# A change to a kernel

A Trainium2 kernel in raw Bass. Each change is traced through the code before it is run; then its result is given, and at the end why.

## The inputs

From the reference program:

~~~python
kernel_name = 'mk_flamingo_gated_d4_seqx_r8_5a6b1c'
~~~

The reference program's inputs, by name, type and shape:

~~~text
x: float32 [8, 56, 256]
ctx_2048: float32 [8, 1500, 256]
mask_BxS2_ik0: int32 [8, 1500]
mask_BxS2_bf1: bool [8, 1500]
g_xattn: float32 [4]
g_ffn: float32 [4]
L0_xattn_Wq: float32 [256, 256]
L0_xattn_bq: float32 [256]
L0_xattn_Wk: float32 [256, 256]
L0_xattn_bk: float32 [256]
L0_xattn_Wv: float32 [256, 256]
L0_xattn_bv: float32 [256]
L0_xattn_Wo: float32 [256, 256]
L0_xattn_bo: float32 [256]
L0_xattn_ln_gamma: float32 [256]
L0_xattn_ln_beta: float32 [256]
L0_xattn_residual_scale: float32 []
L0_ffn_w_gate_router: float32 [8, 256]
L0_ffn_w_gate_proj: float32 [8, 96, 256]
L0_ffn_w_up_proj: float32 [8, 96, 256]
L0_ffn_w_down_proj: float32 [8, 256, 96]
L1_xattn_Wq: float32 [256, 256]
L1_xattn_Wk: float32 [256, 64]
L1_xattn_Wv: float32 [256, 64]
L1_xattn_Wo: float32 [256, 256]
L1_ffn_gate_w: float32 [32, 256]
L1_ffn_Wg: float32 [32, 96, 256]
L1_ffn_Wu: float32 [32, 96, 256]
L1_ffn_Wd: float32 [32, 256, 96]
L2_xattn_Wq: float32 [256, 256]
L2_xattn_Wg: float32 [256, 256]
L2_xattn_bg: float32 [256]
L2_xattn_Wkv: float32 [512, 256]
L2_xattn_Wo: float32 [256, 256]
L2_ffn_W_router: float32 [256, 8]
L2_ffn_We_gate: float32 [8, 256, 176]
L2_ffn_We_up: float32 [8, 256, 176]
L2_ffn_We_down: float32 [8, 176, 256]
L2_ffn_Ws_gate: float32 [256, 352]
L2_ffn_Ws_up: float32 [256, 352]
L2_ffn_Ws_down: float32 [352, 256]
L3_xattn_Wq: float32 [256, 256]
L3_xattn_bq: float32 [256]
L3_xattn_Wkv: float32 [256, 512]
L3_xattn_bkv: float32 [512]
L3_xattn_Wp: float32 [256, 256]
L3_xattn_bp: float32 [256]
L3_ffn_wa: float32 [256, 16]
L3_ffn_rg: float32 [16, 256, 128]
L3_ffn_rgb: float32 [16, 128]
L3_ffn_rw1: float32 [16, 256, 128]
L3_ffn_rb1: float32 [16, 128]
L3_ffn_rw2: float32 [16, 128, 256]
L3_ffn_rb2: float32 [16, 256]
L3_ffn_sg: float32 [2, 256, 128]
L3_ffn_sgb: float32 [2, 128]
L3_ffn_sw1: float32 [2, 256, 128]
L3_ffn_sb1: float32 [2, 128]
L3_ffn_sw2: float32 [2, 128, 256]
L3_ffn_sb2: float32 [2, 256]
~~~

## The kernel

This version passes the check below. Parts that the changes do not touch are left out, as marked.

~~~python
import math
import numpy as np
import concourse.bass as bass
from concourse import mybir
from contextlib import ExitStack
FP32 = mybir.dt.float32
BF16 = mybir.dt.bfloat16
U32 = mybir.dt.uint32
I32 = mybir.dt.int32
U8 = mybir.dt.uint8
ALU = mybir.AluOpType
ACT = mybir.ActivationFunctionType
X_AXIS = mybir.AxisListType.X
XY_AXES = mybir.AxisListType.XY
B, S, D = 8, 56, 256
N_TOK = B * S
TT, NT = 112, 4
T = 1500
# ... lines 19 to 26 left out
class Stage:
# ... lines 28 to 33 left out
    def sem(self, name):
        self.semaphores.append(self.stack.enter_context(self.nc.semaphore(f"{self.name}_{name}")))
        return self.semaphores[-1]
    def sems(self, name, n):
        return [self.sem(f"{name}{k}") for k in range(n)]
# ... lines 39 to 59 left out
def in_order(engine, sem, start=0):
    count = [start]
    def link(instruction):
        count[0] += 1
        instruction.then_inc(sem, 1)
        engine.wait_ge(sem, count[0])
        return count[0]
    return link
# ... lines 68 to 92 left out
def norm_stage(P, k):
    nc = P.nc
    with Stage(nc, f"norm{k}") as st:
# ... lines 96 to 102 left out
        xn_ready, turned_done = st.sem("xn_ready"), st.sems("turned_done", KT)
        block = st.block()
        @block.vector
        def _(dve):
            link = in_order(dve, dve_step)
# ... lines 108 to 132 left out
def ffn_stage(P, k, E, n, F, routing, weight_e, biased=False):
    nc, dram = P.nc, P.dram
    with Stage(nc, f"ffn{k}") as st:
# ... lines 136 to 163 left out
        w_loaded, act_ready, gate_done = st.sems("w_loaded", 2), st.sems("act_ready", 2), st.sems("gate_done", 2)
        up_done, h_ready = st.sems("up_done", 2), st.sems("h_ready", 2)
        down_done, acc_done = st.sems("down_done", 2), st.sems("acc_done", 2)
# ... lines 167 to 221 left out
        def _(act):
# ... lines 223 to 225 left out
            elif routing == "sigmoid":
# ... lines 227 to 240 left out
        def _(dve):
            link = in_order(dve, dve_step)
# ... lines 243 to 253 left out
            else:
# ... lines 255 to 270 left out
                elif routing == "sigmoid":
# ... lines 272 to 330 left out
def xattn0_stage(P):
    nc, dram = P.nc, P.dram
    HH = 8
    with Stage(nc, "xa0") as st:
# ... lines 335 to 337 left out
        mask_i = st.sb("mask_i", [KP, B * KN], I32)
        keep = st.sb("keep", [KP, B * KN])
# ... lines 340 to 343 left out
        ctxT = [st.sb(f"ctxT{s}", [128, KT, T]) for s in range(2)]
        kT = [st.sb(f"kT{s}", [128, 2, T]) for s in range(2)]
# ... lines 346 to 351 left out
        num, den, rden, unit = (st.sb(n, [128, S]) for n in ("num", "den", "rden", "unit"))
# ... lines 353 to 359 left out
        loaded, ctx_loaded = st.sem("loaded"), st.sems("ctx_loaded", 2)
        q_done, q_ready = st.sem("q_done"), st.sem("q_ready")
        proj_done, proj_free = st.sems("proj_done", 2), st.sems("proj_free", 2)
        qblk_ready, att_done = st.sems("qblk_ready", 2), st.sems("att_done", 2)
        score_done, clip_done = st.sems("score_done", 3), st.sems("clip_done", 3)
        exp_done, pv_done, acc_done = st.sems("exp_done", 3), st.sems("pv_done", 3), st.sems("acc_done", 3)
        den_done, taken = st.sem("den_done"), st.sems("taken", 2)
        dve_step, scale_ready = st.sem("dve_step"), st.sems("scale_ready", 2)
# ... lines 368 to 376 left out
        def _(sp):
# ... lines 378 to 382 left out
            with sp.Fori(0, B // 2) as i:
# ... lines 384 to 388 left out
        def _(pe):
# ... lines 390 to 396 left out
            with pe.Fori(0, B // 2) as i:
                for s in range(2):
# ... lines 399 to 414 left out
                    def weigh(m):
# ... lines 416 to 431 left out
                    for m in range(M):
# ... lines 433 to 437 left out
                        if m >= 2:
                            weigh(m - 2)
                        if m == KN + 4:
                            total(0)
                    weigh(M - 2)
                    weigh(M - 1)
                    total(1)
            pe.wait_ge(taken[1], B + 1)
# ... lines 446 to 451 left out
        def _(pool):
            nc.gpsimd.memset(zeros[:], 0.0).then_inc(zeros_ready, 1)
            pool.wait_ge(zeros_ready, 1)
            with pool.Fori(0, B // 2) as i:
# ... lines 456 to 478 left out
        def _(act):
# ... lines 480 to 483 left out
            with act.Fori(0, B // 2) as i:
# ... lines 485 to 504 left out
        def _(dve):
            link = in_order(dve, dve_step)
# ... lines 507 to 509 left out
            with dve.Fori(0, B // 2) as i:
                for s in range(2):
# ... lines 512 to 520 left out
                    def take(h):
# ... lines 522 to 534 left out
                        done(nc.vector.tensor_reduce(den[:], den_m[:].rearrange("p a q -> p q a"), X_AXIS, ALU.add))
                        done(nc.vector.tensor_reduce(num[:], num_m[:].rearrange("p a q -> p q a"), X_AXIS, ALU.add))
                        done(nc.vector.reciprocal(rden[:], den[:]))
                        done(nc.vector.tensor_tensor(unit[:], den[:], rden[:], ALU.mult))
# ... lines 539 to 550 left out
            link = in_order(dve, dve_step, 2 + 9 * 2 * B)
# ... lines 552 to 568 left out
def xattn1_stage(P):
    nc, dram = P.nc, P.dram
    G, HG, GD = 4, 4, 64
    R, NR = 128, 7
    KA = GD + 3
    with Stage(nc, "xa1") as st:
# ... lines 575 to 579 left out
        ctxT = [st.sb(f"ctxT{s}", [128, KT, T]) for s in range(2)]
        kA = [st.sb(f"kA{s}", [KA, T]) for s in range(2)]
        v = [st.sb(f"v{s}", [KP, KN, GD]) for s in range(2)]
        qA = [st.sb(f"qA{s}", [KA, G, HG, S]) for s in range(2)]
        keep = [st.sb(f"keep{s}", [GD + 1, T], U8) for s in range(2)]
        probs = [st.sb(f"probs{r}", [R, T]) for r in range(2)]
        probsT = [st.sb(f"probsT{r}", [KP, KN, R]) for r in range(2)]
        negmax, den, rden = st.sb("negmax", [R, NR]), st.sb("den", [R, NR]), st.sb("rden", [R, NR])
        num_m = st.sb("num_m", [GD, G, HG, S])
        score_ps = st.ps("score", [128, 3, 512])
        turn_ps = [st.ps(f"turn{r}", [128, 512]) for r in range(2)]
        pv_ps = st.ps("pv", [GD, 1024])
        proj_ps = st.ps("proj", [128, 512])
        loaded, ctx_loaded, keep_loaded = st.sem("loaded"), st.sems("ctx_loaded", 2), st.sems("keep_loaded", 2)
        q_done, q_ready = st.sem("q_done"), st.sem("q_ready")
        proj_done, proj_free = st.sem("proj_done"), st.sem("proj_free")
        qA_ready, mask_ready, pv_done = st.sems("qA_ready", 2), st.sems("mask_ready", 2), st.sems("pv_done", 2)
        score_done, max_done, exp_done, norm_done = (st.sem("score_done"), st.sem("max_done"), st.sem("exp_done"),
                                                     st.sem("norm_done"))
        turn_done, turn_free = st.sems("turn_done", 2), st.sems("turn_free", 2)
# ... lines 600 to 607 left out
        def _(sp):
# ... lines 609 to 615 left out
            with sp.Fori(0, B // 2) as i:
# ... lines 617 to 622 left out
        def _(pe):
# ... lines 624 to 632 left out
            with pe.Fori(0, B // 2) as i:
# ... lines 634 to 685 left out
            pe.wait_ge(taken, B + 1)
# ... lines 687 to 692 left out
        def _(pool):
            with pool.Fori(0, B // 2) as i:
# ... lines 695 to 703 left out
        def _(act):
# ... lines 705 to 707 left out
            with act.Fori(0, B // 2) as i:
                for s in range(2):
# ... lines 710 to 723 left out
                    for r in range(NR):
                        act.wait_ge(max_done, NR * b + r + 1)
                        nc.scalar.activation(probs[r % 2][:], score_ps[:, :, 0:KC], ACT.Exp, bias=negmax[:, r:r + 1],
                                             accum_out=den[:, r:r + 1]).then_inc(exp_done, 1)
# ... lines 728 to 731 left out
        def _(dve):
# ... lines 733 to 740 left out
            with dve.Fori(0, B // 2) as i:
                for s in range(2):
# ... lines 743 to 747 left out
                    for r in range(NR):
# ... lines 749 to 755 left out
                        nc.vector.reciprocal(rden[:, r:r + 1], den[:, r:r + 1]).then_inc(dve_step, 1)
# ... lines 757 to 772 left out
def xattn2_stage(P):
    nc, dram = P.nc, P.dram
    with Stage(nc, "xa2") as st:
# ... lines 776 to 781 left out
        ctxT = [st.sb(f"ctxT{s}", [128, KT, T]) for s in range(2)]
# ... lines 783 to 791 left out
        loaded, ctx_loaded = st.sem("loaded"), st.sems("ctx_loaded", 2)
        q_done, q_low, q_exp, gate_done, gate_ready = (st.sem("q_done"), st.sem("q_low"), st.sem("q_exp"),
                                                       st.sem("gate_done"), st.sem("gate_ready"))
        kv_done, low_done, relu_done, exp_done = (st.sems(n, RING) for n in ("kv_done", "low_done", "relu_done", "exp_done"))
        fk_done, used = st.sems("fk_done", RING), st.sems("used", RING)
        v_done = st.sems("v_done", RING)
        sum_done, sum_read, out_done, out_read = st.sems("sum_done", 2), st.sem("sum_read"), st.sem("out_done"), st.sem("out_read")
# ... lines 799 to 804 left out
        def _(sp):
# ... lines 806 to 809 left out
            with sp.Fori(0, B // 2) as i:
# ... lines 811 to 815 left out
        def _(pe):
# ... lines 817 to 825 left out
            with pe.Fori(0, B // 2) as i:
# ... lines 827 to 860 left out
            pe.wait_ge(out_read, B + 1)
# ... lines 862 to 867 left out
        def _(act):
# ... lines 869 to 875 left out
            with act.Fori(0, B // 2) as i:
# ... lines 877 to 886 left out
        def _(dve):
# ... lines 888 to 898 left out
            with dve.Fori(0, B // 2) as i:
# ... lines 900 to 937 left out
def xattn3_stage(P):
    nc = P.nc
    P.kT_dram = nc.dram_tensor("k_parts", (3, D, B, T), BF16).ap()
    P.qT_dram = nc.dram_tensor("q_parts", (3, D, N_TOK), BF16).ap()
    with Stage(nc, "xa3") as keep:
        values = keep.sb("values", [128, B * KN * D])
        P.v32 = values[0:KP].rearrange("p (n d) -> p n d", d=D)
        halves = values[0:KP].bitcast(BF16).rearrange("p (a n) -> p a n", a=4)
        P.v8 = values[0:KP].bitcast(BF16)[:, 0:B * KN * D].rearrange("p (n d) -> p n d", d=D)
# ... lines 947 to 955 left out
def xattn3_keys(P):
    nc, dram = P.nc, P.dram
    KE = KP + 1
    with Stage(nc, "xa3k") as st:
        wkv, bkv = st.sb("wkv", [128, KT, 2 * D]), st.sb("bkv", [128, 2 * D])
        ident16 = st.sb("ident16", [128, 128], BF16)
        ctxT = [st.sb(f"ctxT{s}", [128, KT, T]) for s in range(2)]
# ... lines 963 to 967 left out
        turned = [st.sb(f"turned{h}", [128, T], BF16) for h in range(2)]
# ... lines 969 to 971 left out
        turn_ps = [st.ps(f"turn{h}", [128, 2, 1024], BF16) for h in range(2)]
        loaded, ctx_loaded, ident_ready = st.sem("loaded"), st.sems("ctx_loaded", 2), st.sem("ident_ready")
        kv_done, kv_read = st.sems("kv_done", RING), st.sems("kv_read", RING)
        dve_step, ints_ready, khat_done = st.sem("dve_step"), st.sem("ints_ready"), st.sem("khat_done")
        part_done, rest_done = st.sems("part_done", 3), st.sems("rest_done", 2)
        turn_done, copied, stored = st.sems("turn_done", 2), st.sems("copied", 2), st.sems("stored", 2)
# ... lines 978 to 983 left out
        def steps(engine, batch):
            with engine.Fori(0, B // 2 - 1) as i:
                for s in range(2):
                    batch(2 * i + s, s, 2)
            batch(B - 2, 0, 1)
            batch(B - 1, 1, 0)
        @block.sync
        def _(sp):
# ... lines 992 to 1003 left out
            with sp.Fori(0, B // 2 - 1) as i:
# ... lines 1005 to 1008 left out
            for b in range(B - 2, B):
                store(b)
            for h in range(2):
                sp.wait_ge(stored[h], 16 * 3 * B + 1)
        @block.tensor
        def _(pe):
# ... lines 1015 to 1022 left out
            def turn(b, x):
# ... lines 1024 to 1030 left out
            def batch(b, s, more):
                turns = {5: 0, 9: 1, 11: 2}
                for n in range(KN):
                    if n + RING < KN:
                        if more:
                            project(b + 1, 1 - s, n + RING)
                    elif more == 2:
                        project(b + 2, s, n + RING - KN)
                    if n in turns:
                        turn(b, turns[n])
# ... lines 1041 to 1048 left out
        def _(pool):
# ... lines 1050 to 1052 left out
            def batch(b, s, more):
                pool.wait_ge(part_done[1], b + 1)
                nc.gpsimd.tensor_tensor(kb[s][:], kb[s][:], part[1][:], ALU.subtract).then_inc(rest_done[1], 1)
                if more:
                    khat(b + 1, 1 - s)
            khat(0, 0)
            steps(pool, batch)
        @block.scalar
        def _(act):
            def batch(b, s, more):
                for x, source in enumerate((khat_done, rest_done[0], rest_done[1])):
                    act.wait_ge(source, b + 1)
                    nc.scalar.activation(part[x][:], kb[s][:], ACT.Copy).then_inc(part_done[x], 1)
                    for h in range(2):
                        act.wait_ge(turn_done[h], 3 * b + x + 1)
                        act.wait_ge(stored[h], 16 * (3 * b + x) + 1)
                        nc.scalar.activation(turned[h][:].rearrange("p (a n t) -> p a n t", a=2, n=6),
                                             turn_ps[h][:, :, 0:6 * KE].rearrange("p a (n t) -> p a n t", t=KE)[:, :, :, 0:KP], ACT.Copy)\
                            .then_inc(copied[h], 1)
            steps(act, batch)
        @block.vector
        def _(dve):
            def read(b, s, n):
                dve.wait_ge(kv_done[n % RING], RU * b + n // RING + 1)
                nc.vector.tensor_tensor(kb[s][:, n, :], kv_ps[n % RING][0:KP, 0:D], bkv[0:KP, 0:D], ALU.add)
                nc.vector.tensor_tensor(P.v32[:, bass.ds(b * KN + n, 1), :].rearrange("p o d -> p (o d)"),
                                        kv_ps[n % RING][0:KP, D:2 * D], bkv[0:KP, D:2 * D], ALU.add)\
                    .then_inc(kv_read[n % RING], 1)
            def quantise(b, s, after_another):
                dve.wait_ge(kv_read[RING - 1], RU * b + RU + 1)
                count = [0]
                def done(ins):
                    count[0] += 1
                    ins.then_inc(dve_step, 1)
                    dve.wait_ge(dve_step, 6 * b + count[0] + 1)
                done(nc.vector.tensor_reduce(scale[s][:].rearrange("p n h -> p (n h)"), by_head(kb[s][:]), X_AXIS, ALU.max,
                                             apply_absolute_value=True))
                done(nc.vector.tensor_scalar(scale[s][:], scale[s][:], 1.0 / 127.0, 1e-8, ALU.mult, ALU.max))
                done(nc.vector.reciprocal(inv[s][:], scale[s][:]))
                if after_another:
                    dve.wait_ge(khat_done, b)
                done(nc.vector.tensor_tensor(by_head(ints[:]), by_head(kb[s][:]), wide(inv[s][:]), ALU.mult))
                nc.vector.tensor_scalar(ints[:], ints[:], ROUND, -ROUND, ALU.add, ALU.add).then_inc(ints_ready, 1)
                largest(b, done)
            def largest(b, done):
                done(nc.vector.tensor_reduce(vmax_b[:], P.v32[:, bass.ds(b * KN, KN), :].rearrange("p n d -> p d n"), X_AXIS, ALU.max,
                                             apply_absolute_value=True))
                done(nc.vector.tensor_tensor(P.vmax[:], P.vmax[:], vmax_b[:], ALU.max))
            def batch(b, s, more):
                if more:
                    dve.wait_ge(part_done[2], b + 1)
                for n in range(KN):
                    if more:
                        read(b + 1, 1 - s, n)
                    if n == 7:
                        dve.wait_ge(part_done[0], b + 1)
                        nc.vector.tensor_tensor(kb[s][:], kb[s][:], part[0][:], ALU.subtract).then_inc(rest_done[0], 1)
                if more:
                    quantise(b + 1, 1 - s, True)
            dve.wait_ge(loaded, 32)
            nc.vector.tensor_copy(ident16[:], P.ident[:]).then_inc(ident_ready, 1)
            nc.vector.memset(P.vmax[:], 0.0).then_inc(dve_step, 1)
            for n in range(KN):
                read(0, 0, n)
            quantise(0, 0, False)
            steps(dve, batch)
def xattn3_values_queries(P):
    nc, dram = P.nc, P.dram
    with Stage(nc, "xa3q") as st:
        wq, bq = st.sb("wq", [128, KT, D]), st.sb("bq", [128, D])
        vscaled = [st.sb(f"vscaled{r}", [KP, KN, D]) for r in range(2)]
        vinv, vdiag = st.sb("vinv", [128, 2]), st.sb("vdiag", [128, 2, 128])
        vinv_row = st.sb("vinv_row", [KP, D])
        q, qi, = st.sb("q", [TT, NT, D]), st.sb("qi", [TT, NT, D])
        scale, inv = st.sb("scale", [TT, NT, H]), st.sb("inv", [TT, NT, H])
        part = [st.sb(f"part{x}", [TT, NT, D], BF16) for x in range(3)]
        ident16 = st.sb("ident16", [128, 128], BF16)
        partT = st.sb("partT", [128, 3, 2, N_TOK], BF16)
        q_ps = st.ps("q_ps", [128, NT, D])
        vt_ps, row_ps = st.ps("vt", [128, 512]), st.ps("row", [128, 512])
        turn_ps = [st.ps(f"turn{r}", [128, 1024], BF16) for r in range(2)]
        loaded, q_done, vt_done = st.sem("loaded"), st.sem("q_done"), st.sem("vt_done")
# ... lines 1135 to 1141 stand in the diff
                if b > first:
                    engine.wait_ge(rounded_v[r], b - first)
                engine.tensor_tensor(vscaled[r][:], P.v32[:, b * KN:(b + 1) * KN, :],
                                     vinv_row[:].unsqueeze(1).broadcast_to([KP, KN, D]), ALU.mult).then_inc(scaled_v[r], 1)
                engine.wait_ge(scaled_v[r], b - first + 1)
                if r:
                    engine.wait_ge(scaled_v[0], b // 2 + 1)
                engine.tensor_scalar(P.v8[:, b * KN:(b + 1) * KN, :], vscaled[r][:], ROUND, -ROUND, ALU.add, ALU.add).then_inc(rounded_v[r], 1)
        @block.sync
        def _(sp):
            sp.dma_start(wq[:], dram["x3_wq"].rearrange("(c p) n -> p c n", p=128)).then_inc(loaded, 16)
            sp.dma_start(bq[:], dram["x3_bq"]).then_inc(loaded, 16)
            for x in range(3):
                sp.wait_ge(copied, 2 * x + 2)
                sp.dma_start(P.qT_dram[x].rearrange("(h p) t -> p h t", p=128), partT[:, x]).then_inc(stored, 16)
            sp.wait_ge(stored, 48)
        @block.tensor
        def _(pe):
            load_wait(pe, loaded, 2)
            for j in range(NT):
                for c in range(KT):
                    last = nc.tensor.matmul(q_ps[0:TT, j, :], P.xnT[:, c, j * TT:(j + 1) * TT], wq[:, c, :],
                                            start=(c == 0), stop=(c == KT - 1))
            last.then_inc(q_done, 1)
            pe.wait_ge(parts_done, 1)
            for x in range(3):
                for h in range(2):
                    k = 2 * x + h
                    if k >= 2:
                        pe.wait_ge(copied, k - 1)
                    for j in range(NT):
                        last = nc.tensor.transpose(turn_ps[k % 2][:, j * TT:(j + 1) * TT], part[x][:, j, h * 128:(h + 1) * 128],
                                                   ident16[0:TT, 0:TT])
                    last.then_inc(turn_done, 1)
            for h in range(2):
                last = nc.tensor.transpose(vt_ps[:, h * KP:(h + 1) * KP], P.vmax[:, h * 128:(h + 1) * 128], P.ident[0:KP, 0:KP])
            last.then_inc(vt_done, 1)
            pe.wait_ge(diag_done, 1)
            for h in range(2):
                last = nc.tensor.matmul(row_ps[0:KP, h * 128:(h + 1) * 128], P.ones[:, 0:KP], vdiag[:, h, :], start=True, stop=True)
            last.then_inc(row_done, 1)
        @block.scalar
        def _(act):
            for k in range(6):
                act.wait_ge(turn_done, k + 1)
                nc.scalar.activation(partT[:, k // 2, k % 2, :], turn_ps[k % 2][:, 0:N_TOK], ACT.Copy).then_inc(copied, 1)
        @block.vector
        def _(dve):
            link = in_order(dve, dve_step)
            load_wait(dve, loaded, 2)
            nc.vector.tensor_copy(ident16[:], P.ident[:])
            dve.wait_ge(q_done, 1)
            link(nc.vector.tensor_tensor(q[:], q_ps[0:TT], bq[0:TT, :].unsqueeze(1).broadcast_to([TT, NT, D]), ALU.add))
            link(nc.vector.tensor_scalar(q[:], q[:], 0.25, None, ALU.mult))
            def groups(t):
                return t.rearrange("p j (h e) -> p (j h) e", e=HD)
            def wide(t):
                return t.rearrange("p j h -> p (j h)").unsqueeze(2).broadcast_to([TT, NT * H, HD])
            link(nc.vector.tensor_reduce(scale[:].rearrange("p j h -> p (j h)"), groups(q[:]), X_AXIS, ALU.max, apply_absolute_value=True))
            link(nc.vector.tensor_scalar(scale[:], scale[:], 1.0 / 127.0, 1e-8, ALU.mult, ALU.max))
            link(nc.vector.reciprocal(inv[:], scale[:]))
            link(nc.vector.tensor_tensor(groups(qi[:]), groups(q[:]), wide(inv[:]), ALU.mult))
            link(nc.vector.tensor_scalar(qi[:], qi[:], ROUND, -ROUND, ALU.add, ALU.add))
            link(nc.vector.tensor_tensor(groups(q[:]), groups(qi[:]), wide(scale[:]), ALU.mult))
            for x in range(2):
                link(nc.vector.tensor_copy(part[x][:], q[:]))
                link(nc.vector.tensor_tensor(q[:], q[:], part[x][:], ALU.subtract))
            nc.vector.tensor_copy(part[2][:], q[:]).then_inc(parts_done, 1)
            dve.wait_ge(vt_done, 1)
            link(nc.vector.tensor_reduce(P.v_scale[:], vt_ps[:, 0:2 * KP].rearrange("p (h t) -> p h t", h=2), X_AXIS, ALU.max))
            link(nc.vector.tensor_scalar(P.v_scale[:], P.v_scale[:], 1.0 / 127.0, 1e-8, ALU.mult, ALU.max))
            link(nc.vector.reciprocal(vinv[:], P.v_scale[:]))
            for h in range(2):
                last = nc.vector.tensor_scalar(vdiag[:, h, :], P.ident[:], vinv[:, h:h + 1], None, ALU.mult)
            last.then_inc(diag_done, 1)
            dve.wait_ge(row_done, 1)
            nc.vector.tensor_copy(vinv_row[:], row_ps[0:KP, 0:D]).then_inc(inv_ready, 1)
            dve.wait_ge(inv_ready, 1)
            quantise(nc.vector, 0, 0, VB)
        @block.gpsimd
        def _(pool):
            pool.wait_ge(inv_ready, 1)
            quantise(nc.gpsimd, 1, VB, B)
def attend_order(*streams):
    return [(name, k) for _, name, k in sorted((first + k * step, name, k) for name, count, first, step in streams for k in range(count))]
def xattn3_attend(P):
    nc, dram = P.nc, P.dram
    NK = B * KN
    CHUNK = 2 * KC
    NC = B * T // CHUNK
    NA = NT * NC
    NG = NK // 3
    PER_A, PER_G = NA // 2, NG // 2
    QUARTERS = 4
# ... lines 1236 to 1246 stand in the diff
        qB = [st.sb(f"qB{s}", [128, N_TOK], BF16) for s in range(2)]
        vpad = P.vpad
        zeros, ones16 = st.sb("zeros", [KP, N_TOK], BF16), st.sb("ones16", [KP, HD], BF16)
        ident16 = st.sb("ident16", [128, 128], BF16)
        e = [st.sb(f"e{r}", [KP, 3, N_TOK]) for r in range(2)]
        r8 = [st.sb(f"r8{r}", [KP, 3, N_TOK], BF16) for r in range(2)]
        negmax, esum = ([st.sb(f"{n}{s}", [TT, NT, NC]) for s in range(2)] for n in ("negmax", "esum"))
        diff, corr = st.sb("diff", [TT, NT, NC]), st.sb("corr", [TT, NT, NC])
        negm, m_rest = st.sb("negm", [TT, NT]), st.sb("m_rest", [TT, NT])
        m_parts = st.sb("m_parts", [TT, NT, MROWS], BF16)
        den, rden_h = st.sb("den", [TT, NT]), st.sb("rden_h", [TT, NT])
        ln255 = st.sb("ln255", [128, 1])
        first_ps = [st.ps(f"first{p}", [128, 2, 512]) for p in range(2)]
# ... lines 1260 to 1266 stand in the diff
        keys_scored, keys_exp = st.sem("keys_scored"), st.sem("keys_exp")
        split_done, mT_done, m_ready = st.sem("split_done"), st.sem("mT_done"), st.sem("m_ready")
        diff_done, corr_done = st.sem("diff_done"), st.sem("corr_done")
        round_done, pv_done = st.sems("round_done", 2), st.sems("pv_done", 2)
        dve_step, half_done, half_read = st.sem("dve_step"), st.sem("half_done"), st.sem("half_read")
        pool_step = st.sem("pool_step")
        st.start_at_one(first_summed, keys_exp, round_done, pv_done)
        block = st.block()
        @block.sync
        def _(sp):
            def load_queries(t, loaded, row):
                for g in range(6):
                    sp.dma_start(t[g * HD:(g + 1) * HD, :], P.qT_dram[Q_PART[g], bass.ds(row, HD), :]).then_inc(loaded, 16)
            def load_keys(s, quarter, row):
                b0, nb = quarter * B // QUARTERS, B // QUARTERS
                for g in range(6):
                    sp.dma_start(kS[s][g * HD:(g + 1) * HD, b0 * T:(b0 + nb) * T].rearrange("p (b t) -> p b t", b=nb),
                                 P.kT_dram[K_PART[g], bass.ds(row, HD), b0:b0 + nb, :]).then_inc(k_loaded[s][quarter], 16)
            for s in range(2):
                load_queries(qA[s], qA_loaded[s], s * HD)
                for quarter in range(QUARTERS):
                    load_keys(s, quarter, s * HD)
                load_queries(qB[s], qB_loaded[s], s * HD)
            with sp.Fori(0, H // 2 - 1) as i:
                for s in range(2):
                    h = 2 * i + s
                    sp.wait_ge(first_scored[1], PER_A * h + PER_A)
                    load_queries(qA[s], qA_loaded[s], (h + 2) * HD)
                    for quarter in range(QUARTERS):
                        sp.wait_ge(keys_scored, NG * h + GQ * (quarter + 1))
                        load_keys(s, quarter, (h + 2) * HD)
                    load_queries(qB[s], qB_loaded[s], (h + 2) * HD)
        @block.gpsimd
# ... lines 1300 to 1305 stand in the diff
            for s in range(2):
                nc.gpsimd.tensor_tensor(vpad[s][:, :, s * HD:(s + 1) * HD], P.v8[:, :, s * HD:(s + 1) * HD], ones_wide, ALU.mult)\
                    .then_inc(vpad_ready[s], 1)
            with pool.Fori(0, H // 2 - 1) as i:
                for s in range(2):
                    h = 2 * i + s
                    pool.wait_ge(pv_done[1], PER_G * h + PER_G + 1)
                    nc.gpsimd.tensor_tensor(vpad[s][:, :, bass.ds(i % 4 * (2 * HD) + s * HD, HD)], P.v8[:, :, 0:HD], P.v8[:, :, 0:HD],
                                            ALU.subtract).then_inc(pool_step, 1)
                    pool.wait_ge(pool_step, 3 + h + 1)
                    nc.gpsimd.tensor_tensor(vpad[s][:, :, bass.ds((i + 1) % 4 * (2 * HD) + s * HD, HD)], P.v8[:, :, bass.ds((h + 2) * HD, HD)],
                                            ones_wide, ALU.mult).then_inc(vpad_ready[s], 1)
        @block.tensor
        def _(pe):
            def first(h, s, hs, a):
                p, c, j = a % 2, a // NT, a % NT
                if a == 0:
                    pe.wait_ge(qA_loaded[s], 96 * hs + 96)
                if a % (NA // QUARTERS) == 0:
                    pe.wait_ge(k_loaded[s][a // (NA // QUARTERS)], 96 * hs + 96)
                pe.wait_ge(first_summed[p], PER_A * h + a // 2 + 1)
                for k in range(2):
                    t0 = c * CHUNK + k * KC
                    last = nc.tensor.matmul(first_ps[p][0:TT, k, 0:KC], qA[s][:, j * TT:(j + 1) * TT],
                                            kS[s][:, t0:t0 + KC], start=True, stop=True)
                last.then_inc(first_scored[p], 1)
            def turn(h):
                pe.wait_ge(split_done, h + 1)
                pe.wait_ge(keys_exp, NG * h + 1)
                for j in range(NT):
                    last = nc.tensor.transpose(mT_ps[:, j * TT:(j + 1) * TT], m_parts[:, j, :], ident16[0:TT, 0:TT])
                last.then_inc(mT_done, 1)
            def keys(h, s, hs, g):
                if g == 0:
                    pe.wait_ge(m_ready, h + 1)
                    pe.wait_ge(qB_loaded[s], 96 * hs + 96)
                pe.wait_ge(keys_exp, NG * h + g + 1)
                for k in range(3):
                    t0 = (3 * g + k) * KP
                    last = nc.tensor.matmul(keys_ps[0:KP, k, 0:N_TOK], kS[s][:, t0:t0 + KP], qB[s][:], start=True, stop=True)
                last.then_inc(keys_scored, 1)
            def weigh(h, s, hs, g):
                if g == 0:
                    pe.wait_ge(vpad_ready[s], hs + 1)
                pe.wait_ge(round_done[g % 2], PER_G * h + g // 2 + 2)
                for k in range(3):
                    last = nc.tensor.matmul(out_ps[:, 0:N_TOK], vpad[s][:, 3 * g + k, :], r8[g % 2][:, k, :],
                                            start=False, stop=False, skip_group_check=True)
                last.then_inc(pv_done[g % 2], 1)
            def head(i, s, more=2):
# ... lines 1356 to 1365 stand in the diff
                        keys(h, s, i, k + 2)
                    elif what == "keys" and more:
                        keys(*following, k + 2 - NG)
# ... lines 1369 to 1382 stand in the diff
                nc.tensor.matmul(out_ps[:, 0:N_TOK], zeros[:, 0:128], zeros[:], start=True, stop=False, skip_group_check=True)
                with pe.Fori(4 * half, 4 + 3 * half) as i:
                    for s in range(2):
                        head(i, s)
                if half:
                    head(H // 2 - 1, 0, more=1)
                    head(H // 2 - 1, 1, more=0)
                nc.tensor.matmul(out_ps[:, 0:N_TOK], zeros[:, 0:128], zeros[:], start=False, stop=True, skip_group_check=True)\
                    .then_inc(half_done, 1)
        @block.scalar
        def _(act):
            def first(h, s, a):
                p, c, j = a % 2, a // NT, a % NT
                act.wait_ge(max_done, NA * h + a + 1)
                nc.scalar.activation(first_ps[p][0:TT, :, 0:KC], first_ps[p][0:TT, :, 0:KC], ACT.Exp,
                                     bias=negmax[s][:, j, c:c + 1], accum_out=esum[s][:, j, c:c + 1]).then_inc(first_summed[p], 1)
            def rows(h, s):
                act.wait_ge(mT_done, h + 1)
                nc.scalar.activation(qB[s][QROWS:QROWS + MROWS, :], mT_ps[:, 0:N_TOK], ACT.Copy).then_inc(m_ready, 1)
            def correction(h):
                act.wait_ge(diff_done, h + 1)
                nc.scalar.activation(corr[:], diff[:], ACT.Exp).then_inc(corr_done, 1)
            def exponential(h, g):
                act.wait_ge(keys_scored, NG * h + g + 1)
                act.wait_ge(round_done[g % 2], PER_G * h + g // 2 + 1)
                nc.scalar.activation(e[g % 2][:], keys_ps[0:KP, :, 0:N_TOK], ACT.Exp, bias=ln255[0:KP, :]).then_inc(keys_exp, 1)
            def head(i, s, more=2):
                h = 2 * i + s
                for what, k in attend_order(*ACT_ORDER):
                    if what == "exp":
                        exponential(h, k)
                    elif what == "first" and k + AHEAD < NA and more:
                        first(h + 1, 1 - s, k + AHEAD)
                    elif what == "first" and k + AHEAD >= NA and more == 2:
                        first(h + 2, s, k + AHEAD - NA)
                    elif what == "rows" and more:
                        rows(h + 1, 1 - s)
                    elif what == "corr" and more:
                        correction(h + 1)
            act.wait_ge(prep, 1)
            for a in range(NA):
                first(0, 0, a)
            for a in range(AHEAD):
                first(1, 1, a)
                if a == 0:
                    rows(0, 0)
                    correction(0)
            for half in range(2):
                with act.Fori(4 * half, 4 + 3 * half) as i:
                    for s in range(2):
                        head(i, s)
                if half:
                    head(H // 2 - 1, 0, more=1)
                    head(H // 2 - 1, 1, more=0)
        @block.vector
        def _(dve):
            def first(h, s, a):
                p, c, j = a % 2, a // NT, a % NT
                dve.wait_ge(first_scored[p], PER_A * h + a // 2 + 1)
                nc.vector.tensor_reduce(negmax[s][:, j, c:c + 1], first_ps[p][0:TT, :, 0:KC], XY_AXES, ALU.max, negate=True)\
                    .then_inc(max_done, 1)
            def split(h, s):
                steps = [0]
                def done(ins):
                    steps[0] += 1
                    ins.then_inc(dve_step, 1)
                    dve.wait_ge(dve_step, 8 * h + steps[0])
                dve.wait_ge(max_done, NA * h + NA)
                done(nc.vector.tensor_reduce(negm[:], negmax[s][:], X_AXIS, ALU.min))
                done(nc.vector.tensor_copy(m_parts[:, :, 0], negm[:]))
                done(nc.vector.tensor_tensor(m_rest[:], negm[:], m_parts[:, :, 0], ALU.subtract))
                done(nc.vector.tensor_copy(m_parts[:, :, 1], m_rest[:]))
                done(nc.vector.tensor_tensor(m_rest[:], m_rest[:], m_parts[:, :, 1], ALU.subtract))
                nc.vector.tensor_copy(m_parts[:, :, 2], m_rest[:]).then_inc(split_done, 1)
                nc.vector.tensor_tensor(diff[:], negm[:].unsqueeze(2).broadcast_to([TT, NT, NC]), negmax[s][:], ALU.subtract)\
                    .then_inc(diff_done, 1)
            def denominators(h, s):
                steps = [5]
                def done(ins):
                    steps[0] += 1
                    ins.then_inc(dve_step, 1)
                    dve.wait_ge(dve_step, 8 * h + steps[0])
                dve.wait_ge(corr_done, h + 1)
                done(nc.vector.tensor_tensor(corr[:], corr[:], esum[s][:], ALU.mult))
                done(nc.vector.tensor_reduce(den[:], corr[:], X_AXIS, ALU.add))
                done(nc.vector.reciprocal(rden_h[:], den[:]))
                nc.vector.tensor_scalar(P.rden[:, :, bass.ds(h, 1)].rearrange("p j o -> p (j o)"), rden_h[:], 1.0 / 255.0, None, ALU.mult)
            def rounded(h, g):
                dve.wait_ge(keys_exp, NG * h + g + 2)
                dve.wait_ge(pv_done[g % 2], PER_G * h + g // 2 + 1)
                nc.vector.tensor_scalar(r8[g % 2][:], e[g % 2][:], ROUND, -ROUND, ALU.add, ALU.add).then_inc(round_done[g % 2], 1)
            def head(i, s, more=2):
                h = 2 * i + s
                for what, k in attend_order(*DVE_ORDER):
                    if what == "round":
                        rounded(h, k)
                    elif what == "first" and k + AHEAD < NA and more:
                        first(h + 1, 1 - s, k + AHEAD)
                    elif what == "first" and k + AHEAD >= NA and more == 2:
                        first(h + 2, s, k + AHEAD - NA)
                    elif what == "split" and more:
# ... lines 1484 to 1491 stand in the diff
            nc.vector.memset(ln255[:], math.log(255.0))
            nc.vector.tensor_copy(ident16[:], P.ident[:]).then_inc(prep, 1)
            for a in range(NA):
                first(0, 0, a)
            split(0, 0)
            for a in range(AHEAD):
                first(1, 1, a)
            denominators(0, 0)
            for half in range(2):
                with dve.Fori(4 * half, 4 + 3 * half) as i:
                    for s in range(2):
                        head(i, s)
                if half:
                    head(H // 2 - 1, 0, more=1)
                    head(H // 2 - 1, 1, more=0)
                dve.wait_ge(half_done, half + 1)
                nc.vector.tensor_scalar(P.oT[:, half, :], out_ps[:, 0:N_TOK], P.v_scale[:, half:half + 1], None, ALU.mult).then_inc(half_read, 1)
def xattn3_out(P):
    nc, dram = P.nc, P.dram
    with Stage(nc, "xa3o") as st:
        wp, bp = st.sb("wp", [128, 2, D]), st.sb("bp", [128, D])
        wide = st.sb("wide", [TT, NT, D])
        delta = st.sb("delta", [TT, NT, D])
        turn_ps = [st.ps(f"turn{h}", [128, 512]) for h in range(2)]
        o_ps = st.ps("o", [128, NT, D])
        loaded, wide_done, turn_done, oT_ready, o_done = (
            st.sem(n) for n in ("loaded", "wide_done", "turn_done", "oT_ready", "o_done"))
        dve_step = st.sem("dve_step")
        block = st.block()
        @block.sync
        def _(sp):
            sp.dma_start(wp[:], dram["x3_wp"].rearrange("(c p) n -> p c n", p=128)).then_inc(loaded, 16)
            sp.dma_start(bp[:], dram["x3_bp"]).then_inc(loaded, 16)
        @block.tensor
        def _(pe):
            pe.wait_ge(wide_done, 1)
            for h in range(2):
                for j in range(NT):
                    last = nc.tensor.transpose(turn_ps[h][:, j * TT:(j + 1) * TT], wide[:, j, h * 128:(h + 1) * 128],
                                               P.ident[0:TT, 0:TT])
                last.then_inc(turn_done, 1)
            load_wait(pe, loaded, 2)
            pe.wait_ge(oT_ready, 2)
            for j in range(NT):
                for h in range(2):
                    last = nc.tensor.matmul(o_ps[0:TT, j, :], P.oT[:, h, j * TT:(j + 1) * TT], wp[:, h, :],
                                            start=(h == 0), stop=(h == 1))
            last.then_inc(o_done, 1)
        @block.vector
        def _(dve):
            link = in_order(dve, dve_step)
            nc.vector.tensor_copy(wide[:].rearrange("p j (h e) -> p (j h) e", e=HD),
                                  P.rden[:].rearrange("p j h -> p (j h)").unsqueeze(2).broadcast_to([TT, NT * H, HD])).then_inc(wide_done, 1)
            for h in range(2):
                dve.wait_ge(turn_done, h + 1)
                nc.vector.tensor_tensor(P.oT[:, h, :], P.oT[:, h, :], turn_ps[h][:, 0:N_TOK], ALU.mult).then_inc(oT_ready, 1)
            dve.wait_ge(o_done, 1)
            link(nc.vector.tensor_tensor(delta[:], o_ps[0:TT], bp[0:TT, :].unsqueeze(1).broadcast_to([TT, NT, D]), ALU.add))
            nc.vector.scalar_tensor_tensor(P.x[:], delta[:], P.gates[0:TT, 3:4], P.x[:], ALU.mult, ALU.add)
def finish_stage(P):
    with Stage(P.nc, "finish") as st:
        stored = st.sem("stored")
        block = st.block()
        @block.sync
        def _(sp):
            sp.dma_start(P.out.rearrange("(j p) d -> p j d", p=TT), P.x[:]).then_inc(stored, 16)
            sp.wait_ge(stored, 16)
def build_program(nc, dram, out):
    P = Program(nc, dram, out)
    with ExitStack() as stack:
        def sb(name, shape, dt=FP32):
            return stack.enter_context(nc.sbuf_tensor("s_" + name, shape, dt))
        P.x, P.xn = sb("x", [TT, NT, D]), sb("xn", [TT, NT, D])
        P.xnT = sb("xnT", [128, KT, N_TOK])
        P.ident, P.ones = sb("ident", [128, 128]), sb("ones", [128, 128])
        P.head_mask, P.iota = sb("head_mask", [128, 8]), sb("iota", [128, 32])
        P.gates = sb("gates", [128, 9])
        setup_stage(P)
        stages = [
# ... lines 1571 to 1586 left out
def laid_out(i):
# ... lines 1588 to 1590 left out
    def rows(a):
        return np.broadcast_to(a, (128, a.size))
    def halves(a):
        return a.reshape(2, 128).T
# ... lines 1595 to 1600 left out
    d["g_xattn"], d["g_ffn"] = rows(i["g_xattn"]), rows(i["g_ffn"])
    d["rs"] = rows(i["L0_xattn_residual_scale"].reshape(1))
    for n, s in (("wq", "Wq"), ("wk", "Wk"), ("wv", "Wv"), ("wo", "Wo")):
        d[f"x0_{n}"] = i[f"L0_xattn_{s}"].T
    d["x0_bq"], d["x0_bk"] = halves(i["L0_xattn_bq"]), halves(i["L0_xattn_bk"])
    for n, s in (("bv", "bv"), ("bo", "bo"), ("gamma", "ln_gamma"), ("beta", "ln_beta")):
        d[f"x0_{n}"] = rows(i[f"L0_xattn_{s}"])
    d["mask0"] = i["mask_BxS2_ik0"].reshape(B * KN, KP).T
# ... lines 1609 to 1613 left out
    d["f0_router"] = i["L0_ffn_w_gate_router"].T
    d["f0_w_in"] = gate_up(tr(i["L0_ffn_w_gate_proj"]), tr(i["L0_ffn_w_up_proj"]))
    d["f0_w_down"] = tr(i["L0_ffn_w_down_proj"])
    d["f1_router"] = i["L1_ffn_gate_w"].T
# ... lines 1618 to 1644 left out
    d["x1_k_rows"] = np.stack([np.arange(T, dtype=np.float32), np.ones(T, np.float32)])
    d["x2_wq"], d["x2_wg"], d["x2_wkv"], d["x2_wo"] = (i[f"L2_xattn_{s}"].T for s in ("Wq", "Wg", "Wkv", "Wo"))
# ... lines 1647 to 1650 left out
    d["x3_bq"], d["x3_bp"], d["x3_bkv"] = rows(i["L3_xattn_bq"]), rows(i["L3_xattn_bp"]), rows(i["L3_xattn_bkv"])
    return {k: A(v) for k, v in d.items()}
def kernel(**inputs):
# ... lines 1654 to 1661 left out
    return got.results[0]["out"].reshape(B, S, D)
~~~

## The check

Each version is built for the chip and then run in the instruction-level simulator with its race detector on. The run must end, and the outputs must be finite and agree with the reference within bounds. A version can fail by a data race, a semaphore race, a deadlock, NaN or inf, wrong values, a read of memory that it has not written, or a refusal by the build. The simulator fills memory that was never written with NaN and refuses most reads of bytes that still belong to an earlier tile.

## Change 1, to the kernel above

~~~diff
--- before.py
+++ after.py
@@ -1135,7 +1135,7 @@
         diag_done, row_done, dve_step, inv_ready = (st.sem(n) for n in ("diag_done", "row_done", "dve_step", "inv_ready"))
         scaled_v, rounded_v = st.sems("scaled_v", 2), st.sems("rounded_v", 2)
         parts_done, turn_done, copied, stored = st.sem("parts_done"), st.sem("turn_done"), st.sem("copied"), st.sem("stored")
-        VB = 6
+        VB = 7
         block = st.block()
         def quantise(engine, r, first, end):
             for b in range(first, end):
@@ -1236,11 +1236,11 @@
     GQ = NG // QUARTERS
     QROWS, MROWS = 6 * HD, 3
     K_PART, Q_PART = (0, 0, 0, 1, 1, 2), (0, 1, 2, 0, 1, 0)
-    AHEAD = 4
+    AHEAD, PE_AHEAD = 4, 6
     A_STEP = NG / NA
-    PE_ORDER = [("first", NA, -0.3, A_STEP), ("keys", NG, 1.55, 1.0), ("weigh", NG, 2.1, 1.0), ("turn", 1, 31.54, 1.0)]
-    ACT_ORDER = [("first", NA, 0.3, A_STEP), ("exp", NG, 0.0, 1.0), ("rows", 1, 31.7, 1.0), ("corr", 1, 30.1, 1.0)]
-    DVE_ORDER = [("first", NA, -0.8, A_STEP), ("round", NG, 0.85, 1.0), ("split", 1, 29.6, 1.0), ("den", 1, 31.3, 1.0)]
+    PE_ORDER = [("first", NA, 1.15, A_STEP), ("keys", NG, 1.55, 1.0), ("weigh", NG, 2.4, 1.0), ("turn", 1, 31.24, 1.0)]
+    ACT_ORDER = [("first", NA, 0.4, A_STEP), ("exp", NG, 0.0, 1.0), ("rows", 1, 31.7, 1.0), ("corr", 1, 30.1, 1.0)]
+    DVE_ORDER = [("first", NA, -0.2, A_STEP), ("round", NG, 0.85, 1.0), ("split", 1, 29.6, 1.0), ("den", 1, 31.6, 1.0)]
     with Stage(nc, "xa3a") as st:
         kS = [st.sb(f"kS{s}", [128, B * T], BF16) for s in range(2)]
         qA = [st.sb(f"qA{s}", [128, N_TOK], BF16) for s in range(2)]
@@ -1260,7 +1260,7 @@
         keys_ps = st.ps("keys", [128, 3, 512])
         out_ps = st.ps("out", [128, 512])
         mT_ps = keys_ps[QROWS:QROWS + MROWS, 0, :].bitcast(BF16)
-        prep, vpad_ready = st.sem("prep"), st.sems("vpad_ready", 2)
+        prep, ones_rows, vpad_ready = st.sem("prep"), st.sem("ones_rows"), st.sems("vpad_ready", 2)
         qA_loaded, qB_loaded = st.sems("qA_loaded", 2), st.sems("qB_loaded", 2)
         k_loaded = [st.sems(f"k_loaded{s}_", QUARTERS) for s in range(2)]
         first_scored, first_summed, max_done = st.sems("first_scored", 2), st.sems("first_summed", 2), st.sem("max_done")
@@ -1300,6 +1300,9 @@
         def _(pool):
             link = in_order(pool, pool_step)
             ones_wide = ones16[:].unsqueeze(1).broadcast_to([KP, NK, HD])
+            fill = in_order(pool, ones_rows)
+            fill(nc.gpsimd.memset(kS[0][QROWS:, B * T // 2:], 1.0))
+            fill(nc.gpsimd.memset(kS[1][QROWS:, :], 1.0))
             link(nc.gpsimd.memset(ones16[:], 1.0))
             for s in range(2):
                 link(nc.gpsimd.memset(vpad[s], 0.0))
@@ -1356,10 +1359,10 @@
                 h = 2 * i + s
                 following, then = (h + 1, 1 - s, i + s), (h + 2, s, i + 1)
                 for what, k in attend_order(*PE_ORDER):
-                    if what == "first" and k + AHEAD < NA and more:
-                        first(*following, k + AHEAD)
-                    elif what == "first" and k + AHEAD >= NA and more == 2:
-                        first(*then, k + AHEAD - NA)
+                    if what == "first" and k + PE_AHEAD < NA and more:
+                        first(*following, k + PE_AHEAD)
+                    elif what == "first" and k + PE_AHEAD >= NA and more == 2:
+                        first(*then, k + PE_AHEAD - NA)
                     elif what == "turn" and more:
                         turn(h + 1)
                     elif what == "keys" and k + 2 < NG:
@@ -1369,14 +1372,20 @@
                     elif what == "weigh":
                         weigh(h, s, i, k)
             pe.wait_ge(prep, 1)
+            pe.wait_ge(ones_rows, 1)
             for a in range(NA):
                 first(0, 0, 0, a)
+            pe.wait_ge(ones_rows, 2)
             for a in range(AHEAD):
                 first(1, 1, 0, a)
                 if a == 1:
                     turn(0)
-            for g in range(2):
-                keys(0, 0, 0, g)
+            keys(0, 0, 0, 0)
+            for a in range(AHEAD, AHEAD + 2):
+                first(1, 1, 0, a)
+            keys(0, 0, 0, 1)
+            for a in range(AHEAD + 2, PE_AHEAD):
+                first(1, 1, 0, a)
             for half in range(2):
                 if half:
                     pe.wait_ge(half_read, 1)
@@ -1484,8 +1493,8 @@
                         split(h + 1, 1 - s)
                     elif what == "den" and more:
                         denominators(h + 1, 1 - s)
+            nc.vector.memset(kS[0][QROWS:, :B * T // 2], 1.0)
             for s in range(2):
-                nc.vector.memset(kS[s][QROWS:, :], 1.0)
                 nc.vector.memset(qA[s][QROWS:, :], 0.0)
                 nc.vector.memset(qB[s][QROWS:, :], 0.0)
             nc.vector.memset(zeros[:], 0.0)
~~~

### Trace

1. Hunks in order.
 - (a) `VB = 7`: the DVE/Pool split of `quantise`, touching `vscaled`, `P.v32`, `P.v8`, `scaled_v`, `rounded_v`.
 - (b) `PE_AHEAD = 6` and new positions in `PE_ORDER`, `ACT_ORDER`, `DVE_ORDER`.
 - (c) New semaphore `ones_rows`.
 - (d) Two Pool memsets on `kS` rows 96 and up.
 - (e) PE's head loop uses `PE_AHEAD`.
 - (f) PE prologue: two `ones_rows` waits, and `keys`/`first` interleaved.
 - (g) DVE memsets only columns 0:6000 of `kS[0]`.

2. Constants. The shapes fit KP=125, KN=12, KC=500, HD=16, H=16. Then NC=12, NA=48, NG=32, PER_A=24, PER_G=16, GQ=8, A_STEP=2/3, QROWS=96.

3. Hunk (a). `P.v8` and `P.v32` share bytes. In units of one quarter of a v32 batch, v32[b] is [4b,4b+4) and v8[b] is [2b,2b+2). Can Pool's write of v8[7], [14,16), land on unread v32[3], [12,16)? DVE reads v32[3] at its fourth scaling, and `engine.wait_ge(scaled_v[0], b // 2 + 1)` gives 4 at b=7. That closes it. DVE now writes v8[6], [12,14), after its own waited scalings 0 to 6. Pool reads v32[7], [28,32), which nobody writes. With first=7 Pool skips the `rounded_v` wait and then waits `scaled_v[1]` ≥ 1. DVE's b=6 waits `rounded_v[0]` ≥ 6 and `scaled_v[0]` ≥ 7, both reached. All batches 0 to 7 are covered.

4. Hunks (c), (d), (g): who writes rows 96:128 of `kS`? For kS[0], columns 0:6000 come from DVE and 6000:12000 from Pool's first memset; Pool's second covers all of kS[1]. The DMAs write rows 0:96 only. PE waits `prep` ≥ 1, whose increment is on DVE's last setup copy, on a queue the Trainium skill (PSUM page) calls strict FIFO. It then waits `ones_rows` ≥ 1 before `first(0, ...)` and ≥ 2 before `first(1, ...)`. Pool's `fill` waits on its own count after each memset, so 1 can only mean kS[0] and 2 kS[1]. Only PE reads `kS`. Partition 96 is a quadrant start, and memset on SBUF is legal for Pool. `pool_step` is untouched: `link` still counts 3, matching `3 + h + 1`.

5. PE prologue. `first(1,1,0,4)` waits `first_summed[0]` ≥ 24+2+1 = 27. The start is 1, head 0 adds 24, and ACT's prologue tiles 0 and 2 add 2, giving 27. Tile 5 likewise gets 27 from tiles 1 and 3. `keys(0,0,0,0)` waits `keys_exp` ≥ 1, the start value, and `m_ready` ≥ 1 from `rows(0, 0)`. `keys(...,1)` waits 2, given by ACT's first loop item, `exp` 0. The last range, 6 to 6, is empty. DVE's `denominators(0, 0)` needs `corr_done`, from ACT's prologue. No cycle appears.

6. Tile coverage. PE slot k does tile k+6 for k ≤ 41 and then tiles 0..5 of h+2 for k = 42..47. ACT and DVE start at tile 4. Head 14 (`more=1`) finishes tile 47 at slot 41; head 15 has none. Every tile is scored once. WAR on `first_ps` is held by the `first_summed` wait for tile a−2.

7. Does the new order deadlock? Treat positions as times with offsets P=0, A (ACT) and D (DVE), and require each producer to precede its consumer.
 - PE first k needs ACT first k: 0.4+A < 1.15.
 - ACT first k needs DVE first k: −0.2+D < 0.4+A.
 - DVE first k needs PE slot k−2: −0.183 < −0.2+D, so D > 0.017.
 - ACT exp k needs keys slot k−2: −0.45 < A, and round k−2: D < A+1.15.
 - round k needs exp k: A < D+0.85, and weigh k−2: 0.4 < 0.85+D.
 - keys slot k needs exp k+1: A < 0.55. weigh k needs round k: D < 1.55.

8. Head end. `turn` at 31.24 needs `split` at 29.6 and exp 31 at 31.0, so A < 0.24. `rows` at 31.7 needs turn, so A > −0.46. Keys slot 30 at 31.55 needs `rows`, so A < −0.15. `corr` at 30.1 needs split, so D < A+0.5. `den` at 31.6 needs corr, so A < D+1.5. A = −0.3 and D = 0.1 satisfy every line.

9. Head boundary: PE's weigh 31 at 33.4 runs before the next head's first 0 at 33.15. Could that close a cycle? Weigh 31 only has to follow keys slot 31 (32.55) and round 31, so 33.14 is a valid time for it. Likewise DVE's round 31 may sit at 31.79, after weigh 29 (31.4) and exp 31. ACT's last, 31.73, precedes 32.0. The assignment stands across heads.

10. Half boundary. After head 7 PE waits `half_read`. DVE's last items there need PE tile 3 of h+2 (slot 45), exp 31 and weigh 29, all issued earlier; DVE then gets `half_done`. No cycle.

11. Loads. PE reaches tile 0 of h+2 at 29.15 in head h. SP's quarter 0 waits `keys_scored` ≥ 32h+8, met near position 7; `qA` waits `first_scored[1]` ≥ 24h+24, met in head h−1. Tiles 0..5 stay in quarter 0.

12. `mT_ps` shares bank 0 of `keys_ps`. Turn waits `keys_exp` ≥ 32(h+1)+1, so all exps have read; the next keys wait `m_ready`. PE issues turn (31.24) between slots 29 and 30, the required place. `m_parts` is rewritten by split(h+1) only after tile 47 of h+1, which PE issued after turn(h).

13. `e`, `r8`, `negmax`, `esum` keep their waits. The split at 29.6 follows DVE's tile 47 (28.47), and corr at 30.1 follows ACT's tile 47 (29.07).

14. Weighing. The riskiest access is PE running six tiles ahead, exactly two beyond ACT; the `first_summed` wait bounds it, and step 8's offsets show the tight orders acyclic. The moved ones are held by the two `ones_rows` waits. Left-out `Stage` lines are used as before, with one more semaphore. The forecast is a pass.

Verdict before the run: it passes the check (chance of passing: 93 in 100).

### Result

The version passed the check.

## Why change 1 passed

A near version deadlocked:

~~~text
DeadlockException: Deadlock detected!
simulate(): machine quiescent with 18 timeline(s) still parked — deadlock:
  Core 0: PE waits for ACT, ACT waits for DVE, DVE waits for PE.
  The program has branches, so an instruction said to be still to come may never run.
  Core 0: PE is stuck at I-8693 (Matmult, kernel.py:1332): xa3a_first_summed0 (Sem234) is 219 and must be >= 220. ACT I-11445 (Activation, kernel.py:1406) would add 1, but ACT is stuck at it; 69 more instructions w
~~~

From that version to this one:

~~~diff
--- before.py
+++ after.py
@@ -1237,7 +1237,7 @@
     QROWS, MROWS = 6 * HD, 3
     K_PART, Q_PART = (0, 0, 0, 1, 1, 2), (0, 1, 2, 0, 1, 0)
-    AHEAD, PE_AHEAD = 4, 7
+    AHEAD, PE_AHEAD = 4, 6
     A_STEP = NG / NA
-    PE_ORDER = [("first", NA, 2.0, A_STEP), ("keys", NG, 1.55, 1.0), ("weigh", NG, 2.4, 1.0), ("turn", 1, 31.24, 1.0)]
+    PE_ORDER = [("first", NA, 1.15, A_STEP), ("keys", NG, 1.55, 1.0), ("weigh", NG, 2.4, 1.0), ("turn", 1, 31.24, 1.0)]
     ACT_ORDER = [("first", NA, 0.4, A_STEP), ("exp", NG, 0.0, 1.0), ("rows", 1, 31.7, 1.0), ("corr", 1, 30.1, 1.0)]
     DVE_ORDER = [("first", NA, -0.2, A_STEP), ("round", NG, 0.85, 1.0), ("split", 1, 29.6, 1.0), ("den", 1, 31.6, 1.0)]
~~~

The version holds at the half boundary. DVE waits there with `dve.wait_ge(half_done, half + 1)`, and PE increments `half_done` only after finishing head 7. By then ACT and DVE have reached only tile 3 of head 9, because `AHEAD` is 4. PE's tile a waits in `first_summed` for ACT's tile a-2. With `PE_AHEAD` 6, head 7 ends with tiles 0 to 5 of head 9. Tile 5 waits for 24·9+2+1 = 219 on the odd-tile semaphore, and ACT's tile 3 gives that before the boundary.

The near version had `PE_AHEAD` 7, so head 7 also issued tile 6 of head 9. Its wait is 24·9+3+1 = 220, and the message shows 219 on `xa3a_first_summed0`. The missing increment is ACT's tile 4. ACT reaches it in head 8 and needs DVE's maximum, but DVE is still at `half_done`, which PE has not reached. This matches the reported cycle of PE, ACT and DVE; the message does not name DVE's wait, so that part is likely. The moved position, 2.0 to 1.15, goes with the depth; the position alone is not run. The rule comes from the code: PE may lead by at most `AHEAD` plus the two `first_ps` buffers across this wait.

On a chip. No chip run of this version is shown, and a pass in the simulator leaves that open.

The trace in hindsight. The forecast was right. Step 14 names the limit that decides it, "exactly two beyond ACT", but steps 7 and 8 test it only inside the loop body. Step 10 reaches the half boundary and ends with "No cycle" without counting PE's own slots 46 and 47. These are tiles 4 and 5 of head 9, and both wait for 219, which ACT's tiles 2 and 3 supply. The conclusion is true but the decisive count is missing.

Step 2 rests on left-out constants; the message's 219 and 220 fit its PER_A of 24. Step 14 leaves the `Stage` lines unseen. The pass settles the `VB` overlap and the split `kS` fills for the simulator only.

To carry over. When one engine's software-pipeline lead is deepened, count its last issues before any wait that stops the other engines. Here the lead may exceed theirs by no more than the number of ring buffers.
